# A change to a kernel

A Trainium2 kernel in Tile for eight cores. Each change is traced through the code before it is run; then its result is given, and at the end why.

## The inputs

From the reference program:

~~~python
kernel_name = 'mk_cond_seq_d2_seqx_r4_7568c9'
~~~

The reference program's inputs, by name, type and shape, before any split over the cores:

~~~text
x: bfloat16 [128, 64, 256]
cond_1024: bfloat16 [128, 256]
L0_cond_mat_qkv_w: bfloat16 [768, 256]
L0_cond_q_bias: bfloat16 [256]
L0_cond_v_bias: bfloat16 [256]
L0_cond_scale_mul: bfloat16 [1, 16, 1, 1]
L0_cond_proj_w: bfloat16 [256, 256]
L0_cond_proj_b: bfloat16 [256]
L0_cond_ada_w: bfloat16 [1536, 256]
L0_cond_ada_b: bfloat16 [1536]
L0_cond_fc1_w: bfloat16 [1024, 256]
L0_cond_fc1_b: bfloat16 [1024]
L0_cond_fc2_w: bfloat16 [256, 1024]
L0_cond_fc2_b: bfloat16 [256]
L1_cond_norm_g: bfloat16 [256]
L1_cond_norm_b: bfloat16 [256]
L1_cond_Wq: bfloat16 [256, 256]
L1_cond_bq: bfloat16 [256]
L1_cond_Wk: bfloat16 [256, 256]
L1_cond_bk: bfloat16 [256]
L1_cond_Wv: bfloat16 [256, 256]
L1_cond_bv: bfloat16 [256]
L1_cond_emb_W: bfloat16 [256, 512]
L1_cond_emb_b: bfloat16 [512]
L1_cond_sn_g: bfloat16 [256]
L1_cond_sn_b: bfloat16 [256]
L1_cond_out_W: bfloat16 [256, 256]
L1_cond_out_b: bfloat16 [256]
~~~

## The kernel

This version passes the check below.

~~~python
import math
from contextlib import ExitStack, nullcontext
import concourse.bass as bass
import concourse.tile as tile
from concourse import mybir
from concourse.libnrt import PhysicalAddress, get_dma_mask_from_physical, logical_to_physical_core_id
BF = mybir.dt.bfloat16
F32 = mybir.dt.float32
AF = mybir.ActivationFunctionType
OP = mybir.AluOpType
AX = mybir.AxisListType
ET = mybir.EngineType
NT = 8
NCH = 4
LAG = 2
TPC = 2
CT = 256
def input_shard_spec():
    ax = ("core_a", "core_b", "hbm")
    return {"x": (ax, None, None), "cond_1024": (ax, None)}
def kernel(tc, ins, outs):
    nc = tc.nc
    out = outs[0]
    V, S, G, PE = nc.vector, nc.scalar, nc.gpsimd, nc.tensor
    groups = [list(range(8))]
    with ExitStack() as es:
        cst = es.enter_context(tc.tile_pool(name="cst", bufs=1))
        wk = es.enter_context(tc.tile_pool(name="wk", bufs=3))
        ps_a = es.enter_context(tc.tile_pool(name="ps_a", bufs=3, space=bass.MemoryType.PSUM))
        ps_y = es.enter_context(tc.tile_pool(name="ps_y", bufs=4, space=bass.MemoryType.PSUM))
        ps_b = es.enter_context(tc.tile_pool(name="ps_b", bufs=1, space=bass.MemoryType.PSUM))
        dr = es.enter_context(tc.tile_pool(name="dr", bufs=1, space=bass.MemoryType.DRAM))
        def C(shape, dt, name):
            return cst.tile(shape, dt, name=name)
        def W(shape, dt, name, tag=None, bufs=None):
            return wk.tile(shape, dt, name=name, tag=tag or name, **({"bufs": bufs} if bufs else {}))
        def PA(shape, dt, name):
            return ps_a.tile(shape, dt, name=name, tag="A")
        def PY(shape, dt, name):
            return ps_y.tile(shape, dt, name=name, tag="Y")
        def PB(shape, dt, name):
            return ps_b.tile(shape, dt, name=name, tag="B")
        S.preload_act_table_set("natural_log_exp_and_others")
        startup = tc.manual_schedule(engines={ET.PE, ET.DVE, ET.Activation, ET.Pool})
        startup.__enter__()
        ident = C([128, 128], BF, "ident")
        G.memset(ident[:], 0.0)
        G.affine_select(out=ident[:], in_=ident[:], compare_op=OP.not_equal, fill=1.0, base=0,
                        pattern=[[-1, 128]], channel_multiplier=1)
        nhalf = C([128, NT], F32, "nhalf")
        G.memset(nhalf[:], -0.5)
        ones = C([128, 256], BF, "ones")
        V.memset(ones[:], 0.0)
        V.memset(ones[0:1, :], 1.0)
        x_sb = C([128, NT, 256], BF, "x_sb")
        xv = ins["x"][:, :, :].rearrange("s l c -> (s l) c").rearrange("(t p) c -> p t c", p=128)
        cond_sb = C([16, 256], BF, "cond_sb")
        adaT = C([128, 2, 1536], BF, "adaT")
        qkvT = C([128, 2, 768], BF, "qkvT")
        projT = C([128, 2, 256], BF, "projT")
        fc1T = C([128, 2, 1024], BF, "fc1T")
        fc2T = C([128, 8, 256], BF, "fc2T")
        ada_w = ins["L0_cond_ada_w"]
        def row(name, n, eng):
            t = C([1, n], BF, "r_" + name)
            eng.dma_start(out=t[:], in_=ins[name][:].unsqueeze(0))
            return t
        nc.scalar.dma_start(out=cond_sb[:], in_=ins["cond_1024"][:, :])
        nc.sync.dma_start(out=x_sb[:, 0:2], in_=xv[:, 0:2])
        nc.sync.dma_start_transpose(out=adaT[:, :, 512:1280], in_=ada_w[512:1280, :])
        nc.sync.dma_start_transpose(out=qkvT[:], in_=ins["L0_cond_mat_qkv_w"][:, :])
        adab = row("L0_cond_ada_b", 1536, nc.scalar)
        qb = row("L0_cond_q_bias", 256, nc.scalar)
        smr = C([1, 16], BF, "smr")
        nc.scalar.dma_start(out=smr[:], in_=ins["L0_cond_scale_mul"][:, :, :, :].rearrange("a h b c -> a (h b c)"))
        nc.sync.dma_start(out=x_sb[:, 2:8], in_=xv[:, 2:8])
        nc.sync.dma_start_transpose(out=adaT[:, :, 0:512], in_=ada_w[0:512, :])
        vbias = row("L0_cond_v_bias", 256, nc.scalar)
        projb = row("L0_cond_proj_b", 256, nc.scalar)
        nc.sync.dma_start_transpose(out=projT[:], in_=ins["L0_cond_proj_w"][:, :])
        nc.sync.dma_start_transpose(out=adaT[:, :, 1280:1536], in_=ada_w[1280:1536, :])
        fc1b = row("L0_cond_fc1_b", 1024, nc.sync)
        W1 = C([128, 2, 768], BF, "W1")
        for i, n in enumerate(("L1_cond_Wq", "L1_cond_Wk", "L1_cond_Wv")):
            nc.sync.dma_start(out=W1[:, :, 256 * i:256 * i + 256], in_=ins[n][:, :].rearrange("(k p) o -> p k o", p=128))
        vb_col = C([4, 256], BF, "vb_col")
        for i, n in enumerate(("L1_cond_norm_g", "L1_cond_norm_b", "L1_cond_sn_g", "L1_cond_sn_b")):
            nc.sync.dma_start(out=vb_col[i:i + 1, :], in_=ins[n][:].unsqueeze(0))
        bq = row("L1_cond_bq", 256, nc.sync)
        bv = row("L1_cond_bv", 256, nc.sync)
        nc.sync.dma_start_transpose(out=fc1T[:], in_=ins["L0_cond_fc1_w"][:, :])
        nc.sync.dma_start_transpose(out=fc2T[:], in_=ins["L0_cond_fc2_w"][:, :])
        embW = C([128, 2, 512], BF, "embW")
        nc.sync.dma_start(out=embW[:], in_=ins["L1_cond_emb_W"][:, :].rearrange("(k p) o -> p k o", p=128))
        embb = row("L1_cond_emb_b", 512, nc.sync)
        outW = C([128, 2, 256], BF, "outW")
        nc.sync.dma_start(out=outW[:], in_=ins["L1_cond_out_W"][:, :].rearrange("(k p) o -> p k o", p=128))
        wz = C([128, 512], BF, "wz")
        V.memset(wz[:], 0.0)
        gblk = C([128, 8], BF, "gblk")
        V.tensor_reduce(out=gblk[:], in_=ident[:].rearrange("p (a b) -> p a b", b=16), axis=AX.X, op=OP.max)
        onehot = C([128, 4, 64], BF, "onehot")
        V.tensor_copy(onehot[:], ident[:, :4].unsqueeze(2).to_broadcast([128, 4, 64]))
        gsum = C([128, 32], BF, "gsum")
        G.memset(gsum[:], 0.0)
        G.tensor_copy(gsum[:, 0:8], gblk[:])
        e16 = C([1, 128], BF, "e16")
        G.memset(e16[:], 0.0)
        selg = C([128, 4, 8], BF, "selg")
        G.tensor_copy(selg[:], ident[:].rearrange("p (j a) -> p j a", a=32)[:, :, 0:8])
        expd = C([128, 4, 128], BF, "expd")
        G.tensor_copy(expd[:].rearrange("p j (a b) -> p j a b", b=16),
                      selg[:].unsqueeze(3).to_broadcast([128, 4, 8, 16]))
        def layer_norm(src, eps, act=False):
            st = W([128, TPC, 6], F32, "st")
            mv = W([128, TPC, 2], F32, "mv")
            for t in range(TPC):
                V.bn_stats(st[:, t], src[:, t])
            for t in range(TPC):
                V.bn_aggr(mv[:, t], st[:, t])
            rs = W([128, TPC], F32, "rs")
            ve = W([128, TPC], F32, "ve")
            V.tensor_scalar(ve[:], mv[:, :, 1], eps, None, OP.add)
            G.tensor_tensor(rs[:], ve[:], nhalf[:, :TPC], OP.pow)
            xh = W([128, TPC, 256], BF, "xh")
            if act:
                nb = W([128, TPC], F32, "nb")
                V.scalar_tensor_tensor(nb[:], mv[:, :, 0], -1.0, rs[:], OP.mult, OP.mult)
                for t in range(TPC):
                    S.activation(xh[:, t], src[:, t], AF.Identity, scale=rs[:, t:t + 1], bias=nb[:, t:t + 1])
                return xh
            for t in range(TPC):
                V.tensor_scalar(xh[:, t], src[:, t], mv[:, t, 0:1], rs[:, t:t + 1], OP.subtract, OP.mult)
            return xh
        w = PB([128, 512], F32, "warm")
        for _ in range(8):
            PE.matmul(w[:], lhsT=ident[:], rhs=wz[:], start=True, stop=True)
        ctp = PA([128, 2, 16], BF, "ctp")
        for k in range(2):
            PE.transpose(ctp[:, k], cond_sb[:, 128 * k:128 * k + 128], ident[:16, :16])
        ex = C([128, 32], F32, "ex")
        S.activation(ex[:], ctp[:].rearrange("p a b -> p (a b)"), AF.Exp, scale=-1.0)
        xh0 = layer_norm(x_sb[:, 0:2], 1e-6)
        V.tensor_scalar(ex[:], ex[:], 1.0, None, OP.add)
        V.reciprocal(ex[:], ex[:])
        scT = C([128, 2, 16], BF, "scT")
        V.tensor_tensor(scT[:].rearrange("p a b -> p (a b)"), ex[:], ctp[:].rearrange("p a b -> p (a b)"), OP.mult)
        smp = PB([128, 1], F32, "smp")
        for j in range(2):
            G.tensor_copy(e16[:, 32 * j:32 * j + 8], smr[:, 8 * j:8 * j + 8])
        PE.matmul(smp[:], lhsT=e16[:], rhs=ones[0:1, 0:1], start=True, stop=True)
        lsc = C([128, 1], F32, "lsc")
        V.tensor_scalar(lsc[:], smp[:], float(math.log(100.0)), 10.0 * math.log(2.0), OP.min, OP.add)
        def ada_pair(i):
            adp = PB([128, 4, 16], F32, "adp")
            for blk in range(4):
                col = (512, 1024)[blk // 2] + 256 * i + 128 * (blk % 2)
                for k in range(2):
                    PE.matmul(adp[:, blk], lhsT=adaT[:, k, col:col + 128], rhs=scT[:, k], start=(k == 0), stop=False)
                PE.matmul(adp[:, blk], lhsT=adab[:, col:col + 128], rhs=ones[0:1, :16], start=False, stop=True)
            sc = C([128, 2, 16], BF, f"sc{i}")
            V.tensor_scalar(sc[:], adp[:, 0:2], 1.0, None, OP.add)
            sh = C([128, 2, 16], BF, f"sh{i}")
            V.tensor_copy(sh[:], adp[:, 2:4])
            return sc, sh
        state0 = {}
        def dense(*specs):
            ts = [cst.tile([128, 2, 16, 64], BF, name=name, tag=tag) for _, name, tag in specs]
            for t, (_, name, _) in zip(ts, specs):
                P_[name] = t[:].rearrange("p k s l -> p k (s l)")
            def fill(c):
                for t, (src, _, _) in zip(ts, specs):
                    state0["dense"] = G.tensor_copy(t[:, :, 4 * c:4 * c + 4], src[:, :, 4 * c:4 * c + 4].unsqueeze(3).to_broadcast([128, 2, 4, 64]))
            return fill
        sc1, sh1 = ada_pair(0)
        P_ = {"sc1": sc1, "sh1": sh1}
        P_["f1"] = dense((sc1[:], "S1", "D0"), (sh1[:], "H1", "D2"))
        P_["f1"](0)
        def columns(rowt, n, name, dt=F32):
            p = PB([128, n], F32, "colp")
            for k in range(n):
                PE.matmul(p[:, k:k + 1], lhsT=rowt[:, 128 * k:128 * k + 128], rhs=ones[0:1, 0:1], start=True, stop=True)
            t = C([128, n], dt, name)
            state0["columns"] = V.tensor_copy(t[:], p[:])
            return t
        qbc = columns(qb, 2, "qbc")
        start_end = state0["columns"]
        pool_end = state0["dense"]
        startup.__exit__(None, None, None)
        brow = C([128, 5, 256], BF, "brow")
        V.memset(brow[:], 0.0)
        def gammas():
            gmp = PB([16, 512], F32, "gmp")
            for k in range(2):
                PE.matmul(gmp[:], lhsT=scT[:, k], rhs=adaT[:, k, 0:512], start=(k == 0), stop=False)
            PE.matmul(gmp[:], lhsT=ones[0:1, :16], rhs=adab[:, 0:512], start=False, stop=True)
            gms = C([16, 512], BF, "gms")
            S.activation(gms[:], gmp[:], AF.Copy)
            gmd = dr.tile([16, 512], BF, name="gmd")
            nc.sync.dma_start(out=gmd[:], in_=gms[:])
            Gam = C([128, NT, 512], BF, "Gam")
            gv = gmd[:].rearrange("(t two) c -> two t c", two=2)
            for h in range(2):
                nc.sync.dma_start(out=Gam[64 * h:64 * h + 64], in_=gv[h:h + 1].broadcast_to([64, NT, 512]))
            return Gam
        def transposed(xh):
            tp = PA([128, 2, 256], BF, "tp")
            for t in range(TPC):
                for k in range(2):
                    PE.transpose(tp[:, k, 128 * t:128 * t + 128], xh[:, t, 128 * k:128 * k + 128], ident[:])
            return tp
        def tok(c):
            return slice(CT * c, CT * c + CT)
        x1 = C([128, NT, 256], BF, "x1")
        x2 = C([128, NT, 256], BF, "x2")
        y_out = x1
        state = {"last_exp0": None, "last_gelu": None, "exps": 0, "gelus": 0}
        def after_gelu():
            return tc.issue_after(state["last_gelu"].ins) if state["last_gelu"] is not None else nullcontext()
        Vas = []
        for i in range(NCH):
            va = C([128, TPC, 16, 17], BF, f"va{i}")
            G.memset(va[:, :, :, 16:17], 1.0)
            Vas.append(va)
        def attn(c, safe):
            cs = slice(2 * c, 2 * c + 2)
            if c == 0 and not safe:
                xh = xh0
            else:
                with (nullcontext() if safe else tc.issue_after(start_end.ins)):
                    xh = layer_norm(x_sb[:, cs], 1e-6)
                    if c:
                        P_["f1"](c)
            yield
            tp = transposed(xh)
            xm = W([128, 2, CT], BF, "xm")
            V.tensor_tensor(xm[:], tp[:], P_["S1"][:, :, tok(c)], OP.mult)
            V.tensor_tensor(xm[:], xm[:], P_["H1"][:, :, tok(c)], OP.add)
            yield
            raw = W([128, 2, 2, CT], BF, "raw", bufs=3)
            sq = W([128, 2, 2, CT], BF, "sq", bufs=2)
            for i in range(2):
                p = PA([128, 2, CT], F32, "qkp")
                for m in range(2):
                    col = 256 * i + 128 * m
                    for k in range(2):
                        PE.matmul(p[:, m], lhsT=qkvT[:, k, col:col + 128], rhs=xm[:, k], start=(k == 0), stop=(k == 1))
                if i == 0:
                    for m in range(2):
                        S.activation(raw[:, i, m], p[:, m], AF.Identity, bias=qbc[:, m:m + 1])
                        S.activation(sq[:, i, m], p[:, m], AF.Square, bias=qbc[:, m:m + 1])
                else:
                    S.activation(raw[:, i], p[:], AF.Copy)
                    S.activation(sq[:, i], p[:], AF.Square)
            vp = PA([128, TPC, 256], F32, "vp")
            for t in range(TPC):
                for k in range(2):
                    PE.matmul(vp[:, t], lhsT=xm[:, k, 128 * t:128 * t + 128], rhs=qkvT[:, k, 512:768], start=(k == 0), stop=(k == 1))
            va = Vas[c]
            S.activation(va[:, :, :, 0:16], vp[:].rearrange("p t (h d) -> p t h d", d=16), AF.Copy)
            yield
            ssp = PB([128, CT], F32, "ssp")
            for j in range(4):
                PE.matmul(ssp[32 * j:32 * j + 32], lhsT=gsum[:], rhs=sq[:, j // 2, j % 2], start=True, stop=True, tile_position=(0, 32 * j))
            ssm = W([128, CT], F32, "ssm")
            V.tensor_scalar(ssm[:], ssp[:], 1e-24, None, OP.max)
            S.activation(ssm[:], ssm[:], AF.Ln, scale=float(2 ** 20))
            rT = W([128, CT], BF, "rT")
            S.activation(rT[:], ssm[:], AF.Exp, scale=-0.5, bias=lsc[:])
            yield
            nrm = W([128, 2, 2, CT], BF, "nrm", bufs=3)
            for i in range(2):
                rp = PA([128, 2, CT], F32, "rp")
                for m in range(2):
                    state["rp"] = PE.matmul(rp[:, m], lhsT=expd[:, 2 * i + m], rhs=rT[:], start=True, stop=True)
                nrm_i = V.tensor_tensor(nrm[:, i], raw[:, i], rp[:], OP.mult)
            odd = W([128, 2, 2, CT], BF, "odd", bufs=3)
            state["odd"] = nc.sync.dma_start(out=odd[0:112], in_=nrm[16:128])
            if not safe and c == 0:
                with tc.issue_after(state["rp"].ins), tc.issue_after(nrm_i.ins):
                    l1_params()
                    P_["Gam"] = gammas()
                    proj_bias()
                    ffn_params()
            srcs = (nrm, odd)
            yield
            nm4 = None
            if safe:
                mxr = W([128, TPC, 4, 32], BF, "mxr", bufs=1)
                V.memset(mxr[:], 0.0)
                mx = W([128, 4, TPC, 4], BF, "mx", bufs=1)
                spq = [PY([128, 512], F32, "spq") for _ in range(4)]
                for par in range(2):
                    for m in range(2):
                        for t in range(TPC):
                            for s in range(2):
                                for g in range(4):
                                    o = (t * 4 + m * 2 + par) * 64
                                    a, b = 32 * g, 32 * g + 16
                                    tk = slice(128 * t + 64 * s, 128 * t + 64 * s + 64)
                                    PE.matmul(spq[g][64 * s:64 * s + 64, o:o + 64], lhsT=srcs[par][a:b, 0, m, tk],
                                              rhs=srcs[par][a:b, 1, m, tk], start=True, stop=True, tile_position=(a, 64 * s))
                for g in range(4):
                    V.tensor_reduce(out=mx[:, g], in_=spq[g][:].rearrange("p (t j k) -> p t j k", t=2, k=64),
                                    axis=AX.X, op=OP.max)
                for rg in range(4):
                    for t in range(TPC):
                        V.tensor_copy(mxr[:, t, rg, 0:16].rearrange("p (g j) -> p g j", j=4), mx[:, :, t])
                mtp = PA([128, CT], BF, "mtp")
                for t in range(TPC):
                    PE.transpose(mtp[:, 128 * t:128 * t + 128], mxr[:, t].rearrange("p a b -> p (a b)"), ident[:])
                nm4 = W([128, CT], BF, "nm4", bufs=1)
                V.tensor_scalar(nm4[:], mtp[:], -1.0, None, OP.mult)
            P = W([128, 4, TPC, 4, 64], BF, "P", tag="big", bufs=3)
            sp = [PY([128, 512], F32, "sp") for _ in range(4)]
            for par in range(2):
                for m in range(2):
                    for t in range(TPC):
                        for s in range(2):
                            for g in range(4):
                                j = m * 2 + par
                                o = (t * 4 + j) * 64
                                a, b = 32 * g, 32 * g + 16
                                tk = slice(128 * t + 64 * s, 128 * t + 64 * s + 64)
                                state["sp"] = PE.matmul(sp[g][64 * s:64 * s + 64, o:o + 64], lhsT=srcs[par][a:b, 1, m, tk], rhs=srcs[par][a:b, 0, m, tk],
                                          start=True, stop=not safe, tile_position=(a, 64 * s))
                                if safe:
                                    PE.matmul(sp[g][64 * s:64 * s + 64, o:o + 64], lhsT=P_["sel"][a:b, 4 * g + j], rhs=nm4[a:b, tk],
                                              start=False, stop=True, tile_position=(a, 64 * s))
            for g in range(4):
                e = S.activation(P[:, g].rearrange("p t j q -> p (t j q)"), sp[g][:], AF.Exp)
            state["last_exp0"] = e
            state["exps"] += 1
            yield
            rec = W([128, TPC, 16], F32, "rec")
            on = W([128, TPC, 16, 16], BF, "on")
            for t in range(TPC):
                o_ = PY([128, 16, 17], F32, "op")
                for h in range(16):
                    m, g, par = h // 8, (h % 8) // 2, h % 2
                    for s in range(2):
                        PE.matmul(o_[64 * s:64 * s + 64, h], lhsT=P[64 * s:64 * s + 64, g, t, m * 2 + par], rhs=va[64 * s:64 * s + 64, t, h],
                                  start=True, stop=True, tile_position=(64 * s, 64 * s))
                V.reciprocal(rec[:, t], o_[:, :, 16])
                V.tensor_tensor(on[:, t], o_[:, :, 0:16], rec[:, t].unsqueeze(2).to_broadcast([128, 16, 16]), OP.mult)
            yield
            tp2 = transposed(on[:].rearrange("p t h d -> p t (h d)"))
            oT = W([128, 2, CT], BF, "oT")
            S.activation(oT[:], tp2[:], AF.Copy)
            yield
            pp = PA([128, TPC, 256], F32, "pp")
            for t in range(TPC):
                for k in range(2):
                    PE.matmul(pp[:, t], lhsT=oT[:, k, 128 * t:128 * t + 128], rhs=projT[:, k], start=(k == 0), stop=False)
                PE.matmul(pp[:, t], lhsT=ones[:, :128], rhs=brow[:, 0], start=False, stop=True)
            tt = W([128, TPC, 256], BF, "tt")
            V.tensor_tensor(tt[:], pp[:], P_["Gam"][:, cs, 0:256], OP.mult)
            V.tensor_tensor(x1[:, cs], tt[:], x_sb[:, cs], OP.add)
            yield
        def proj_bias():
            vbc = columns(vbias, 2, "vbc", BF)
            pbp = PB([1, 256], F32, "pbp")
            for k in range(2):
                PE.matmul(pbp[:], lhsT=vbc[:, k:k + 1], rhs=projT[:, k], start=(k == 0), stop=False)
            PE.matmul(pbp[:], lhsT=ones[0:1, 0:1], rhs=projb[:], start=False, stop=True)
            V.tensor_copy(brow[0:1, 0], pbp[:])
        def ffn_params():
            nc.sync.dma_start(out=brow[0:1, 1], in_=ins["L0_cond_fc2_b"][:].unsqueeze(0))
            nc.sync.dma_start(out=brow[0:1, 4], in_=ins["L1_cond_out_b"][:].unsqueeze(0))
            sc2, sh2 = ada_pair(1)
            P_["f2"] = dense((sc2[:], "S2", "D1"), (sh2[:], "H2", "D3"))
            P_.update(sc2=sc2, sh2=sh2, f1c=columns(fc1b, 8, "f1c"))
        def ffn(c):
            cs = slice(2 * c, 2 * c + 2)
            xh = layer_norm(x1[:, cs], 1e-6)
            P_["f2"](c)
            yield
            tp = transposed(xh)
            xm = W([128, 2, CT], BF, "xm")
            V.tensor_tensor(xm[:], tp[:], P_["S2"][:, :, tok(c)], OP.mult)
            V.tensor_tensor(xm[:], xm[:], P_["H2"][:, :, tok(c)], OP.add)
            yield "exps"
            hT = W([128, 8, CT], BF, "hT", tag="big", bufs=3)
            for q in range(4):
                hp = PY([128, 2, CT], F32, "hp")
                for fi in range(2):
                    f = 2 * q + fi
                    for k in range(2):
                        PE.matmul(hp[:, fi], lhsT=fc1T[:, k, 128 * f:128 * f + 128], rhs=xm[:, k], start=(k == 0), stop=(k == 1))
                with (tc.issue_after(state["last_exp0"].ins) if state["last_exp0"] is not None else nullcontext()):
                    for fi in range(2):
                        f = 2 * q + fi
                        state["last_gelu"] = S.activation(hT[:, f], hp[:, fi], AF.Gelu, bias=P_["f1c"][:, f:f + 1])
                if q % 2:
                    yield
            state["gelus"] += 1
            fp = PA([128, TPC, 256], F32, "fp")
            for t in range(TPC):
                for f in range(8):
                    PE.matmul(fp[:, t], lhsT=hT[:, f, 128 * t:128 * t + 128], rhs=fc2T[:, f], start=(f == 0), stop=False)
                PE.matmul(fp[:, t], lhsT=ones[:, :128], rhs=brow[:, 1], start=False, stop=True)
            tt = W([128, TPC, 256], BF, "tt")
            V.tensor_tensor(tt[:], fp[:], P_["Gam"][:, cs, 256:512], OP.mult)
            V.tensor_tensor(x2[:, cs], tt[:], x1[:, cs], OP.add)
            yield
        def l1_params():
            quiet = tc.issue_after(pool_end.ins)
            quiet.__enter__()
            Gt = C([128, NT, 256], BF, "Gt")
            cv = ins["cond_1024"][:, :].rearrange("(t two) c -> two t c", two=2)
            for h in range(2):
                nc.sync.dma_start(out=Gt[64 * h:64 * h + 64], in_=cv[h:h + 1].broadcast_to([64, NT, 256]))
            vcp = PB([128, 2, 4], BF, "vcp")
            for k in range(2):
                PE.transpose(vcp[:, k], vb_col[:, 128 * k:128 * k + 128], ident[:4, :4])
            vc = C([128, 2, 4], F32, "vc")
            V.tensor_copy(vc[:], vcp[:])
            nb_bf = C([128, 2], BF, "nb_bf")
            V.tensor_copy(nb_bf[:], vcp[:, :, 1])
            W1g = C([128, 2, 768], BF, "W1g")
            for k in range(2):
                G.tensor_tensor(W1g[:, k], W1[:, k], vc[:, k, 0:1].to_broadcast([128, 768]), OP.mult)
            hsum = C([128, 2, 16], F32, "hsum")
            wqv = W1g[:, :, 0:256].rearrange("p k (h d) -> p k h d", d=16)
            V.tensor_reduce(out=hsum[:], in_=wqv, axis=AX.X, op=OP.add)
            V.tensor_scalar(hsum[:], hsum[:], 1.0 / 16, None, OP.mult)
            for k in range(2):
                V.tensor_tensor(wqv[:, k], wqv[:, k], hsum[:, k].unsqueeze(2).to_broadcast([128, 16, 16]), OP.subtract)
            outWh = C([128, 2, 256], BF, "outWh")
            G.tensor_scalar(outWh[:], outW[:], 0.5, None, OP.mult)
            qbf = C([1, 256], F32, "qbf")
            for i, (col, br) in enumerate(((0, bq), (512, bv))):
                p = PB([1, 256], F32, "qvp")
                for k in range(2):
                    PE.matmul(p[:], lhsT=nb_bf[:, k:k + 1], rhs=W1[:, k, col:col + 256], start=(k == 0), stop=False)
                PE.matmul(p[:], lhsT=ones[0:1, 0:1], rhs=br[:], start=False, stop=True)
                if i == 0:
                    bsum = C([1, 16], F32, "bsum")
                    pv = p[:].rearrange("p (h d) -> p h d", d=16)
                    V.tensor_reduce(out=bsum[:], in_=pv, axis=AX.X, op=OP.add)
                    V.tensor_scalar(bsum[:], bsum[:], 1.0 / 16, None, OP.mult)
                    V.tensor_tensor(qbf[:].rearrange("p (h d) -> p h d", d=16), pv, bsum[:].unsqueeze(2).to_broadcast([1, 16, 16]), OP.subtract)
                    G.tensor_copy(brow[0:1, 2], qbf[:])
                else:
                    V.tensor_copy(brow[0:1, 3], p[:])
            emp = PB([128, 4, 16], F32, "emp")
            for blk in range(4):
                for k in range(2):
                    PE.matmul(emp[:, blk], lhsT=embW[:, k, 128 * blk:128 * blk + 128], rhs=scT[:, k], start=(k == 0), stop=False)
                PE.matmul(emp[:, blk], lhsT=embb[:, 128 * blk:128 * blk + 128], rhs=ones[0:1, :16], start=False, stop=True)
            em1 = C([128, 2, 16], F32, "em1")
            V.tensor_scalar(em1[:], emp[:, 0:2], 1.0, None, OP.add)
            Ac = C([128, 2, 16], BF, "Ac")
            Bc = C([128, 2, 16], BF, "Bc")
            for k in range(2):
                V.tensor_scalar(Ac[:, k], em1[:, k], vc[:, k, 2:3], None, OP.mult)
                V.scalar_tensor_tensor(Bc[:, k], em1[:, k], vc[:, k, 3:4], emp[:, 2 + k], OP.mult, OP.add)
            qc0 = columns(brow[0:1, 2], 2, "qc0")
            qshift = C([128, 2], F32, "qshift")
            G.tensor_scalar(qshift[:], qc0[:], -40.0, None, OP.add)
            noh = C([128, 4, 64], BF, "noh")
            G.tensor_scalar(noh[:], onehot[:, 0:4], -1.0, None, OP.mult)
            mkrs = []
            for i in range(3):
                t = C([128, 256], BF, f"mkr{i}")
                G.memset(t[:], 0.0)
                mkrs.append(t)
            nohv = noh[:].rearrange("p a b -> p (a b)")
            g2 = C([128, 2], BF, "g2")
            V.tensor_reduce(out=g2[:], in_=gblk[:].rearrange("p (g a) -> p a g", a=2), axis=AX.X, op=OP.max)
            v1s, ctxs = [], []
            for i in range(3):
                t = C([128, 2, 4, 34], BF, f"ctx{i}")
                G.tensor_copy(t[:, :, :, 32:34].rearrange("p s j a -> p (s j) a"), g2[:].unsqueeze(1).to_broadcast([128, 8, 2]))
                ctxs.append(t)
                t = C([128, TPC, 8, 33], BF, f"v1_{i}")
                G.memset(t[:, :, :, 32:33], 1.0)
                v1s.append(t)
            state["late"] = G.tensor_copy(W([128, 8], BF, "latet")[:], gblk[:])
            quiet.__exit__(None, None, None)
            P_.update(W1g=W1g, outWh=outWh, Gt=Gt, mkrs=mkrs, v1s=v1s, ctxs=ctxs, nohv=nohv, g2=g2, qshift=qshift, qc0=qc0, Ac=Ac, Bc=Bc, qbf=qbf)
        def safety_flag():
            onec = C([128, 1], BF, "onec")
            G.memset(onec[:], 1.0)
            wsq = W([128, 2, 256], BF, "wsq", tag="u")
            G.tensor_tensor(wsq[:], P_["W1g"][:, :, 0:256], P_["W1g"][:, :, 0:256], OP.mult)
            n2p = PB([1, 256], F32, "n2p")
            for k in range(2):
                PE.matmul(n2p[:], lhsT=onec[:], rhs=wsq[:, k], start=(k == 0), stop=(k == 1))
            bad = W([1, 256], F32, "bad", tag="th")
            V.tensor_scalar(bad[:], n2p[:], (110.0 / 16.0) ** 2, None, OP.is_gt)
            G.tensor_tensor(P_["qbf"][:], P_["qbf"][:], P_["qbf"][:], OP.mult)
            V.scalar_tensor_tensor(bad[:], P_["qbf"][:], 100.0, bad[:], OP.is_gt, OP.max)
            V.scalar_tensor_tensor(bad[:, 0:16], smr[:], math.log(80.0), bad[:, 0:16], OP.is_gt, OP.max)
            badr = C([1, 1], F32, "badr")
            V.tensor_reduce(out=badr[:], in_=bad[:], axis=AX.X, op=OP.max)
            flag = C([1, 1], mybir.dt.int32, "flag")
            V.tensor_copy(flag[:], badr[:])
            P_["flag"] = flag
        def open_collective():
            land = C([128, 7, NT, 256], BF, "land")
            land2 = dr.tile([128, 7, NT, 256], BF, name="land2")
            cc = es.enter_context(tc.collective(replica_groups=groups, shared_outs=[land[:], land2[:]], sems=NCH + 1))
            tc.add_manual_dep(cc.barrier_signals[0], state["late"].ins.name,
                              mybir.DependencyInfo(mybir.DependencyClass.NoSync, mybir.DependencyReason.DATA), reason="after the attention")
            P_.update(land=land, land2=land2, cc=cc)
        def layer1(c, safe):
            W1g, outWh, Gt, mkrs, v1s, ctxs, nohv, g2, qshift = (P_[k] for k in ("W1g", "outWh", "Gt", "mkrs", "v1s", "ctxs", "nohv", "g2", "qshift"))
            cs = slice(2 * c, 2 * c + 2)
            xh = layer_norm(x2[:, cs], 1e-5, True)
            if c == 0:
                P_["f3"] = dense((P_["Ac"][:], "Ad", "D0"), (P_["Bc"][:], "Bd", "D1"))
            yield
            tp = transposed(xh)
            xn = W([128, 2, CT], BF, "xn", tag="xm")
            S.activation(xn[:], tp[:], AF.Copy)
            yield
            ktp = PA([128, 2, CT], F32, "ktp")
            for m in range(2):
                for k in range(2):
                    PE.matmul(ktp[:, m], lhsT=W1g[:, k, 256 + 128 * m:384 + 128 * m], rhs=xn[:, k], start=(k == 0), stop=(k == 1))
            mk = W([128, 2, 4], BF, "mk")
            V.tensor_reduce(out=mk[:], in_=ktp[:].rearrange("p m (s l) -> p m s l", l=64), axis=AX.X, op=OP.max)
            mkp = PB([4, 256], BF, "mkp")
            for m in range(2):
                PE.transpose(mkp[:, 128 * m:128 * m + 128], mk[:, m], ident[:])
            mkr = mkrs[c % 3]
            V.tensor_copy(mkr[0:4], mkp[:])
            yield "gelus"
            kp = PA([128, TPC, 256], F32, "kp")
            for t in range(TPC):
                for k in range(2):
                    PE.matmul(kp[:, t], lhsT=xn[:, k, 128 * t:128 * t + 128], rhs=W1g[:, k, 256:512], start=(k == 0), stop=False)
                PE.matmul(kp[:, t], lhsT=nohv[:, 128 * t:128 * t + 128], rhs=mkr[:], start=False, stop=True)
            Ek = W([128, TPC, 256], BF, "Ek")
            with after_gelu():
                S.activation(Ek[:], kp[:], AF.Exp)
            vp = PA([128, TPC, 256], F32, "v1p")
            for t in range(TPC):
                for k in range(2):
                    PE.matmul(vp[:, t], lhsT=xn[:, k, 128 * t:128 * t + 128], rhs=W1g[:, k, 512:768], start=(k == 0), stop=False)
                PE.matmul(vp[:, t], lhsT=ones[:, :128], rhs=brow[:, 3], start=False, stop=True)
            v1 = v1s[c % 3]
            S.activation(v1[:, :, :, 0:32], vp[:].rearrange("p t (g d) -> p t g d", d=32), AF.Copy)
            yield
            nmq = None
            if safe:
                qn = PA([128, TPC, 256], F32, "qn")
                for t in range(TPC):
                    for k in range(2):
                        PE.matmul(qn[:, t], lhsT=xn[:, k, 128 * t:128 * t + 128], rhs=W1g[:, k, 0:256], start=(k == 0), stop=False)
                    PE.matmul(qn[:, t], lhsT=ones[:, :128], rhs=brow[:, 2], start=False, stop=True)
                mq = W([128, TPC, 16], BF, "mq", bufs=1)
                V.tensor_reduce(out=mq[:], in_=qn[:].rearrange("p t (h d) -> p t h d", d=16), axis=AX.X, op=OP.max)
                mqp = PA([16, CT], BF, "mqp")
                for t in range(TPC):
                    PE.transpose(mqp[:, 128 * t:128 * t + 128], mq[:, t], ident[:])
                nmq = W([16, CT], BF, "nmq", bufs=1)
                V.tensor_scalar(nmq[:], mqp[:], -1.0, None, OP.mult)
            qp = PA([128, 2, CT], F32, "q1p")
            for m in range(2):
                for k in range(2):
                    PE.matmul(qp[:, m], lhsT=W1g[:, k, 128 * m:128 * m + 128], rhs=xn[:, k], start=(k == 0), stop=(k == 1 and not safe))
                if safe:
                    PE.matmul(qp[:, m], lhsT=P_["exph"][:, m], rhs=nmq[:], start=False, stop=True)
            Eq = W([128, 2, CT], BF, "Eq", tag="oT")
            with after_gelu():
                for m in range(2):
                    S.activation(Eq[:, m], qp[:, m], AF.Exp, bias=(P_["qc0"] if safe else qshift)[:, m:m + 1])
            yield
            cp = [PY([128, 4, 64], F32, "cp") for _ in range(2)]
            for t in range(TPC):
                for m in range(2):
                    for s in range(2):
                        for g in range(4):
                            PE.matmul(cp[s][32 * g:32 * g + 32, 2 * t + m, 0:33],
                                      lhsT=Ek[64 * s:64 * s + 64, t, 128 * m + 32 * g:128 * m + 32 * g + 32],
                                      rhs=v1[64 * s:64 * s + 64, t, 4 * m + g], start=True, stop=True, tile_position=(64 * s, 32 * g))
            rd = W([128, 2, 4], F32, "rd")
            mr = W([128, 8, 2], BF, "mr")
            for s in range(2):
                V.reciprocal(rd[:, s], cp[s][:, :, 32])
            V.tensor_tensor(mr[:], g2[:].unsqueeze(1).to_broadcast([128, 8, 2]),
                            rd[:].rearrange("p s j -> p (s j)").unsqueeze(2).to_broadcast([128, 8, 2]), OP.mult)
            ctx = ctxs[c % 3]
            for s in range(2):
                V.tensor_tensor(ctx[:, s, :, 0:32].rearrange("p j (a l) -> p j a l", l=16),
                                cp[s][:, :, 0:32].rearrange("p j (a l) -> p j a l", l=16),
                                mr[:, 4 * s:4 * s + 4].unsqueeze(3).to_broadcast([128, 4, 2, 16]), OP.mult)
            yield
            yn = W([128, TPC, 2, 4, 32], BF, "yn", tag="on")
            rq = W([128, 4, 4, 2], F32, "rq")
            yp = [PY([128, 4, 64], F32, "yp") for _ in range(4)]
            for t in range(TPC):
                for m in range(2):
                    for s in range(2):
                        for g in range(4):
                            PE.matmul(yp[g][64 * s:64 * s + 64, 2 * t + m, 0:34],
                                      lhsT=Eq[32 * g:32 * g + 32, m, 128 * t + 64 * s:128 * t + 64 * s + 64],
                                      rhs=ctx[32 * g:32 * g + 32, s, 2 * t + m], start=True, stop=True, tile_position=(32 * g, 64 * s))
            for g in range(4):
                V.reciprocal(rq[:, g], yp[g][:, :, 32:34])
                V.tensor_tensor(yn[:, :, :, g].rearrange("p t m (a l) -> p (t m) a l", l=16),
                                yp[g][:, :, 0:32].rearrange("p j (a l) -> p j a l", l=16),
                                rq[:, g].unsqueeze(3).to_broadcast([128, 4, 2, 16]), OP.mult)
            yield
            P_["f3"](c)
            yh = layer_norm(yn[:].rearrange("p t m g l -> p t (m g l)"), 1e-5, True)
            yield
            tp3 = transposed(yh)
            hm = W([128, 2, CT], BF, "hm")
            V.tensor_tensor(hm[:], tp3[:], P_["Ad"][:, :, tok(c)], OP.mult)
            G.tensor_tensor(hm[:], hm[:], P_["Bd"][:, :, tok(c)], OP.add)
            th = W([128, 2, CT], BF, "th")
            with after_gelu():
                S.activation(th[:], hm[:], AF.Tanh, scale=0.5)
            yield
            u = W([128, 2, CT], BF, "u")
            V.tensor_tensor(u[:], hm[:], th[:], OP.mult)
            yield
            fp = PA([128, TPC, 256], F32, "fop")
            for t in range(TPC):
                ts_ = slice(128 * t, 128 * t + 128)
                for k in range(2):
                    PE.matmul(fp[:, t], lhsT=hm[:, k, ts_], rhs=outWh[:, k], start=(k == 0), stop=False)
                for k in range(2):
                    PE.matmul(fp[:, t], lhsT=u[:, k, ts_], rhs=outWh[:, k], start=False, stop=False)
                PE.matmul(fp[:, t], lhsT=ones[:, :128], rhs=brow[:, 4], start=False, stop=True)
            tt = W([128, TPC, 256], BF, "tt")
            V.tensor_tensor(tt[:], fp[:], Gt[:, cs], OP.mult)
            (G if c < NCH - 1 else V).tensor_tensor(y_out[:, cs], tt[:], x2[:, cs], OP.add)
        entered = []
        def ship(cs, dst_tile, sem):
            cc = P_["cc"]
            for arm in tc.SwitchCoreId([ET.Pool], n=128):
                r = arm.logical % 8
                if r == 0:
                    if not entered:
                        cc.wait_entry_barrier(synchronizes=[])
                    continue
                dst = logical_to_physical_core_id(arm.logical - r, arm.node_id_4)
                pa = PhysicalAddress.from_phys(dst, node_id=arm.node_id_4)
                cc.remote_dma(dst_tile[:, r - 1, cs], y_out[:, cs], remote_sem=sem, pid=pa.pnc, routing_id=pa.rid,
                              dma_engine_mask=get_dma_mask_from_physical(arm.pa.phys, dst))
            entered.append(1)
        ov = out[:, :, :].rearrange("s l c -> (s l) c").rearrange("(r t p) c -> p r t c", r=8, p=128)
        def store(cs, src_tile, sem):
            cc = P_["cc"]
            for arm in tc.SwitchCoreId([ET.Pool, ET.SP], n=128):
                if arm.logical % 8 == 0:
                    nsend = sum(bin(get_dma_mask_from_physical(logical_to_physical_core_id(arm.logical + r, arm.node_id_4), arm.pa.phys)).count("1") for r in range(1, 8))
                    cc.wait_inc(sem, nsend, acquire=[src_tile[:, :, cs]])
                    nc.sync.dma_start(out=ov[:, 0, cs], in_=y_out[:, cs])
                    for r in range(7):
                        nc.sync.dma_start(out=ov[:, r + 1, cs], in_=src_tile[:, r, cs])
        def cslice(c):
            return slice(2 * c, 2 * c + 2)
        def chunk(c, safe, deliver):
            yield from attn(c, safe)
            yield from ffn(c)
            if not safe and c == NCH - 1:
                safety_flag()
            yield from layer1(c, safe)
            if deliver:
                if c == 0:
                    open_collective()
                cc = P_["cc"]
                ship(cslice(c), P_["land"], cc.sems[c])
                yield
                if c:
                    store(cslice(c - 1), P_["land"], cc.sems[c - 1])
        def wavefront(gens, lag):
            n = len(gens)
            prog, need, done = [0] * n, [None] * n, [False] * n
            while not all(done):
                for c in range(n):
                    if done[c] or (c and not done[c - 1] and prog[c - 1] - prog[c] < lag):
                        continue
                    if need[c] is not None and state[need[c]] < n:
                        continue
                    try:
                        need[c] = next(gens[c])
                        prog[c] += 1
                    except StopIteration:
                        done[c] = True
        wavefront([chunk(c, False, True) for c in range(NCH)], LAG)
        land, land2, cc, flag, sc1, sc2, sh1 = (P_[k] for k in ("land", "land2", "cc", "flag", "sc1", "sc2", "sh1"))
        store(cslice(NCH - 1), land, cc.sems[NCH - 1])
        unsafe = nc.values_load(flag[0:1, 0:1], min_val=0, max_val=1)
        state.update(last_exp0=None, last_gelu=None, exps=0, gelus=0)
        with tc.If(unsafe != 0):
            sel = W([128, 16, 64], BF, "sel", tag="sq", bufs=2)
            selr = C([128, 32], F32, "selr")
            V.tensor_reduce(out=selr[:], in_=ident[:].rearrange("p (g r) -> p r g", r=32), axis=AX.X, op=OP.max)
            V.tensor_copy(sel[:], selr[:, 0:16].unsqueeze(2).to_broadcast([128, 16, 64]))
            P_["sel"] = sel
            exph = W([16, 2, 128], BF, "exph", tag="hm")
            V.tensor_copy(exph[:].rearrange("p m (a b) -> p m a b", b=16),
                          ident[0:16, 0:16].rearrange("p (m a) -> p m a", a=8).unsqueeze(3).to_broadcast([16, 2, 8, 16]))
            eh = C([16, 2, 128], BF, "eh")
            V.tensor_copy(eh[:], exph[:])
            P_["exph"] = eh
            P_["f1"] = dense((sc1[:], "S1", "D0"), (sh1[:], "H1", "D2"))
            P_["f1"](0)
            P_["f2"] = dense((sc2[:], "S2", "D1"), (P_["sh2"][:], "H2", "D3"))
            for step in (lambda c: attn(c, True), ffn):
                for c in range(NCH):
                    for _ in step(c):
                        pass
            for c in range(NCH):
                for _ in layer1(c, True):
                    pass
            ship(slice(0, NT), land2, cc.sems[NCH])
            store(slice(0, NT), land2, cc.sems[NCH])
~~~

## The check

Each version is built for the chip and then run in the instruction-level simulator with its race detector on. The run must end, and the outputs must be finite and agree with the reference within bounds. A version can fail by a data race, a semaphore race, a deadlock, NaN or inf, wrong values, a read of memory that it has not written, or a refusal by the build. The simulator fills memory that was never written with NaN and refuses most reads of bytes that still belong to an earlier tile. Tile gives a tile its slot at its first write; tiles of one tag take their slots in the order in which the code first writes them, while other ready work may be reordered; a deadlock over slots is found when the kernel is built.

## Change 1, to the kernel above

~~~diff
--- before.py
+++ after.py
@@ -12,7 +12,7 @@
 ET = mybir.EngineType
 NT = 8
 NCH = 4
-LAG = 2
+LAG = 1
 TPC = 2
 CT = 256
 def input_shard_spec():
@@ -672,12 +672,15 @@
         def wavefront(gens, lag):
             n = len(gens)
             prog, need, done = [0] * n, [None] * n, [False] * n
+            moved = True
             while not all(done):
+                free, moved = not moved, False
                 for c in range(n):
-                    if done[c] or (c and not done[c - 1] and prog[c - 1] - prog[c] < lag):
+                    if done[c] or (c and not free and not done[c - 1] and prog[c - 1] - prog[c] < lag):
                         continue
                     if need[c] is not None and state[need[c]] < n:
                         continue
+                    moved = True
                     try:
                         need[c] = next(gens[c])
                         prog[c] += 1
~~~

### Trace

1. Hunk 1: `LAG` goes from 2 to 1. It is used only in `wavefront(..., LAG)`, so it alters the order in which the four `chunk` generators emit code. No shape, bank count or semaphore changes, but the order of first writes inside the shared tags "A", "Y" and "B" does. Hunk 2: `moved` and `free` are added; a pass that advances nothing lets the next pass ignore the lag.

2. Host logic of the new loop. First pass: `moved = True`, so `free = False` and `moved = False`. Chunk 0 steps and `prog[0]` is 1. Chunk 1 tests `1 - 0 < 1`, which is false, so it steps in the same pass. Chunks 2 and 3 do the same. After pass 1, `prog` is [1,1,1,1], and after pass k it is [k,k,k,k]. With lag 2, chunk 1 would have met `1 - 0 < 2` and waited, leaving each chunk one step behind the previous one: [4,3,2,1] after pass 4. The change therefore puts the chunks in lockstep.

3. Can `wavefront` itself spin for ever? Steps of `attn` are: 1 `xh`, 2 `xm`, 3 `va`, 4 `rT`, 5 `nrm`/`odd`, 6 `sp` and exps, 7 `op`, 8 `oT`, 9 `x1`. Then `ffn` gives 10 and 11, where it yields "exps". By pass 6 all four chunks have run `state["exps"] += 1`, so the gate is open at 11. Gelus are counted in step 14 and required after step 17, so that gate is open too. Every pass moves something and `free` stays False. Closed.

4. Early steps with four chunks and `bufs=3`. `xh` of chunk 3 needs one earlier `xh` released; chunk 0's transposes need only `tp`, an "A" tile ahead of chunk 3's. No cycle there. `sq` has two slots: chunk 2's waits for chunk 0's `ssp` matmuls, which use "B", and no step 3 tile stands before them in "B". Closed.

5. `raw`, three slots: chunk 3's write waits for chunk 0's `V.tensor_tensor(nrm[:, i], raw[:, i], rp[:], OP.mult)`, where `rp` is an "A" tile. Chunk 3's `qkp`, `qkp`, `vp` can occupy all three "A" slots first. Does that block `rp`? The `vp` tile drains into `Vas[3]`, a separate constant tile, so one slot returns and `rp` of chunk 0 proceeds. Closed by `va = Vas[c]`.

6. `nrm` and `odd`, three slots: chunk 3 waits for chunk 0's score matmuls. They write "Y" and not "A", so `rp` tiles held by chunk 3 do not stop them. Closed.

7. Step 6, pass 6. `P = W(..., tag="big", bufs=3)` and `sp = [PY([128, 512], F32, "sp") for _ in range(4)]`. Each `sp` tile is 512 × 4 = 2048 bytes, one bank, and "Y" has four slots, so one chunk's scores take the whole tag. The code order in "Y" is now four `sp` tiles for chunk 0, four for 1, four for 2, four for 3, and only then the `op` tiles of pass 7. In "big" it is P0, P1, P2, P3.

8. Following the slots: the exps of chunks 0, 1 and 2 fill P0, P1 and P2 and return their banks each time. Chunk 3's sixteen-column-block matmuls then take all four "Y" slots. They return only after `S.activation(P[:, g]..., sp[g][:], AF.Exp)` for chunk 3. Its first write to P3 needs a "big" slot, so P0, P1 or P2 must be released.

9. What releases P0? Its last reader is step 7's `PE.matmul(o_[...], lhsT=P[64 * s:64 * s + 64, g, t, m * 2 + par], ...)`, with `o_ = PY([128, 16, 17], F32, "op")`. That is a "Y" tile, ordered after chunk 3's `sp`. P1 and P2 wait on still later `op` tiles. So `op` of chunk 0 waits for an `sp` bank of chunk 3, that bank waits for the exp, the exp waits for P3's slot, and the slot waits for `op`. Could reordering escape? First writes inside "Y" keep code order, so `op` cannot pass `sp` of chunk 3. The cycle holds on every schedule.

10. Does the old order avoid it for a concrete reason? With lag 2, chunk 3 reaches step 6 in pass 9, while chunk 0's `op` was emitted in pass 7 and P0 is free by then. The stagger was what broke the cycle.

11. Remaining places: `free` adds no chip instruction, and `ship`/`store` keep chunk order inside each pass, with `open_collective` in chunk 0 first. No other fault is met earlier.

12. Forecast: the slot cycle between "Y" (four banks) and "big" (three slots) at step 6/7 is certain, and it is found when the kernel is built, before any value could go wrong. The version fails by deadlock.

Verdict before the run: it deadlocks (chance of passing: 4 in 100).

### Result

The version deadlocked.

~~~text
concourse.bass_interp.DeadlockException: Deadlock detected!
Tile op_954 (needed by I-955, InstMatmult from kernel.py::342) is waiting for a slot of tag 'Y' of pool 'ps_y' (bufs=4); all of that tag's slots are held by sp_880, sp_881, sp_882, sp_883.
Tile P_879 (needed by I-948, InstActivation from kernel.py::331) is waiting for a slot of tag 'big' of pool 'wk' (bufs=3); all of that tag's slots are held by P_660, P_733, P_806.
Tile Bd_1620 (needed by I-2203, InstTensorCopy from kernel.py::173) is waiting for a slot of tag 'D1' of pool 'cst' (bufs=1); all of that tag's slots are held by S2_614.
If the tiles on a line above must be live at the same time, raise bufs= for their tag or give some of them another tag.
Core 0, ins I-956, InstMatmult from kernel.py::342 deadlocked waiting for instruction I-955, InstMatmult from kernel.py::342 to start in instruction I-956
Core 0, ins I-957, InstMatmult from kernel.py::342 deadlocked waiting for instruction I-955, InstMatmult from kernel.py::342 to start in instruction I-957
Core 0, ins I-959, InstMatmult from kernel.py::342 deadlocked waiting for instruction I-957, InstMatmult from kernels/tile_own_b
~~~

## Trying a fix

Steps 7 to 9 found it: op_954 waits for sp_880 to sp_883 in 'Y', and P_879 for P_660, P_733, P_806 in 'big'. Lockstep needs four live P; the 'xm' slots and the % 3 rings mkrs, v1s, ctxs carry the same slip. Bd_1620 merely waits for S2_614.

~~~diff
--- before.py
+++ after.py
@@ -234,5 +234,5 @@
             yield
             tp = transposed(xh)
-            xm = W([128, 2, CT], BF, "xm")
+            xm = W([128, 2, CT], BF, "xm", bufs=4)
             V.tensor_tensor(xm[:], tp[:], P_["S1"][:, :, tok(c)], OP.mult)
             V.tensor_tensor(xm[:], xm[:], P_["H1"][:, :, tok(c)], OP.add)
@@ -312,5 +312,5 @@
                 nm4 = W([128, CT], BF, "nm4", bufs=1)
                 V.tensor_scalar(nm4[:], mtp[:], -1.0, None, OP.mult)
-            P = W([128, 4, TPC, 4, 64], BF, "P", tag="big", bufs=3)
+            P = W([128, 4, TPC, 4, 64], BF, "P", tag="big", bufs=4)
             sp = [PY([128, 512], F32, "sp") for _ in range(4)]
             for par in range(2):
@@ -377,9 +377,9 @@
             yield
             tp = transposed(xh)
-            xm = W([128, 2, CT], BF, "xm")
+            xm = W([128, 2, CT], BF, "xm", bufs=4)
             V.tensor_tensor(xm[:], tp[:], P_["S2"][:, :, tok(c)], OP.mult)
             V.tensor_tensor(xm[:], xm[:], P_["H2"][:, :, tok(c)], OP.add)
             yield "exps"
-            hT = W([128, 8, CT], BF, "hT", tag="big", bufs=3)
+            hT = W([128, 8, CT], BF, "hT", tag="big", bufs=4)
             for q in range(4):
                 hp = PY([128, 2, CT], F32, "hp")
@@ -462,5 +462,5 @@
             G.tensor_scalar(noh[:], onehot[:, 0:4], -1.0, None, OP.mult)
             mkrs = []
-            for i in range(3):
+            for i in range(NCH):
                 t = C([128, 256], BF, f"mkr{i}")
                 G.memset(t[:], 0.0)
@@ -470,5 +470,5 @@
             V.tensor_reduce(out=g2[:], in_=gblk[:].rearrange("p (g a) -> p a g", a=2), axis=AX.X, op=OP.max)
             v1s, ctxs = [], []
-            for i in range(3):
+            for i in range(NCH):
                 t = C([128, 2, 4, 34], BF, f"ctx{i}")
                 G.tensor_copy(t[:, :, :, 32:34].rearrange("p s j a -> p (s j) a"), g2[:].unsqueeze(1).to_broadcast([128, 8, 2]))
@@ -513,5 +513,5 @@
             yield
             tp = transposed(xh)
-            xn = W([128, 2, CT], BF, "xn", tag="xm")
+            xn = W([128, 2, CT], BF, "xn", tag="xm", bufs=4)
             S.activation(xn[:], tp[:], AF.Copy)
             yield
@@ -525,5 +525,5 @@
             for m in range(2):
                 PE.transpose(mkp[:, 128 * m:128 * m + 128], mk[:, m], ident[:])
-            mkr = mkrs[c % 3]
+            mkr = mkrs[c]
             V.tensor_copy(mkr[0:4], mkp[:])
             yield "gelus"
@@ -541,5 +541,5 @@
                     PE.matmul(vp[:, t], lhsT=xn[:, k, 128 * t:128 * t + 128], rhs=W1g[:, k, 512:768], start=(k == 0), stop=False)
                 PE.matmul(vp[:, t], lhsT=ones[:, :128], rhs=brow[:, 3], start=False, stop=True)
-            v1 = v1s[c % 3]
+            v1 = v1s[c]
             S.activation(v1[:, :, :, 0:32], vp[:].rearrange("p t (g d) -> p t g d", d=32), AF.Copy)
             yield
@@ -583,5 +583,5 @@
             V.tensor_tensor(mr[:], g2[:].unsqueeze(1).to_broadcast([128, 8, 2]),
                             rd[:].rearrange("p s j -> p (s j)").unsqueeze(2).to_broadcast([128, 8, 2]), OP.mult)
-            ctx = ctxs[c % 3]
+            ctx = ctxs[c]
             for s in range(2):
                 V.tensor_tensor(ctx[:, s, :, 0:32].rearrange("p j (a l) -> p j a l", l=16),
~~~

A fourth 'big' slot lets chunk 3's exps free 'Y'. A fourth xm spares chunk 3's first hp from waiting on chunk 0's later hp, and its ktp on chunk 0's q1p. Four mkrs, v1s and ctxs keep chunk 3 from overwriting chunk 0's unread data. The additions total 7,232 bytes per partition; a hand count near 208,000 against about 212,800 leaves little room. That total, or an overlooked slot cycle, is the risk. Chance of passing: 80 in 100.

The patched version passed the check.

The pass confirms that the nine hunks, which change ten lines, together suffice; the patched version was not run on a chip. The fourth 'big' slot cures the reported cycle and `LAG = 1` stays. The cost is 7,232 bytes per partition. The hunks for 'xm' and the rings rest on reading alone, as no run tested them apart. The rings share the depth of three, but the fault there would be an overwrite, not a slot wait. Each `bufs=4` should follow `NCH`.

## Why change 1 failed

The deciding rule is stated under the check above: tiles of one tag are first written in code order, so `op` cannot overtake chunk 3's `sp`. In the kernel before the change, `LAG = 2` put chunk 3's scores in pass 9, after the `op` tiles of chunks 0, 1 and 2.

On a chip. The build stops while the instructions are being ordered, so no program exists and nothing reaches a chip.

The trace in hindsight. The forecast was right, and step 9 decided it. One description is false. Step 8 says "sixteen-column-block matmuls"; each `sp` tile has eight column blocks of 64, written by sixteen matmuls over two partition halves. The cycle does not depend on it.

Steps 2, 3 and 10 recount correctly. The message lists no wait on "raw", "nrm", "sq" or "A", which supports the closings in steps 4 to 6.

The trace did not foresee the D1 wait and stopped at the first fault. By the code, lockstep also strains three-deep storage later: "xm" slots by order, and the `c % 3` rings by an overwrite that no slot rule catches. The patched version covers both, though no run showed either alone.

To carry over. When a change to a software-pipeline lag brings chunks into the same phase, write out the new first-write order of each shared tag. Then check whether the last chunk's producers can fill one tag while waiting for a slot in another that only later tiles of the first tag can release. Check also every hand-made ring indexed by chunk: its depth must cover the chunks that are now live together.
